# A change to a kernel

A Trainium2 kernel in raw Bass. Each change is traced through the code before it is run; then its result is given, and at the end why.

## The inputs

From the reference program:

~~~python
kernel_name = 'mk_seq_preln_d1_jaxref_r8_1cd66c'
~~~

The reference program's inputs, by name, type and shape:

~~~text
L0_attn_x: float32 [16, 256, 128]
L0_attn_Wq: float32 [8, 128, 128]
L0_attn_bq: float32 [8, 128]
L0_attn_Wk: float32 [8, 128, 128]
L0_attn_bk: float32 [8, 128]
L0_attn_Wv: float32 [8, 128, 128]
L0_attn_bv: float32 [8, 128]
L0_attn_Wo: float32 [8, 128, 128]
L0_attn_bo: float32 [8, 128]
L0_attn_g1: float32 [8, 128]
L0_attn_be1: float32 [8, 128]
L0_attn_g2: float32 [8, 128]
L0_attn_be2: float32 [8, 128]
L0_attn_W1: float32 [8, 128, 512]
L0_attn_c1: float32 [8, 512]
L0_attn_W2: float32 [8, 512, 128]
L0_attn_c2: float32 [8, 128]
L0_attn_gf: float32 [128]
L0_attn_bef: float32 [128]
L0_ffn_gamma: float32 [128]
L0_ffn_beta: float32 [128]
L0_ffn_router_w: float32 [8, 128]
L0_ffn_W1: float32 [8, 128, 512]
L0_ffn_W2: float32 [8, 512, 128]
~~~

## The kernel

This version passes the check below. Parts that the changes do not touch are left out, as marked.

~~~python
from contextlib import ExitStack
import numpy as np
import concourse.bass as bass
from concourse import mybir
F32 = mybir.dt.float32
F32R = mybir.dt.float32r
ALU = mybir.AluOpType
ACT = mybir.ActivationFunctionType
AX = mybir.AxisListType
P = 128
LAYERS = 8
EXPERTS = 8
HEADS, HEAD = 16, 8
FF = 4
HALVES = 8
T = 4
# ... lines 17 to 23 stand in the diff
KVW = P + HEADS
VW = P + 2
C_GIN, C_BIN = 0, 8
# ... lines 27 to 33 left out
R_G1, R_B1, R_C2 = 3, 4, 5
R_BK = 6
def wait(eng, sem, count):
    if not isinstance(count, int) or count > 0:
        eng.wait_ge(sem, count)
# ... lines 39 to 42 left out
def upto(l, s, h, per=1, base=0):
    return l * (HALVES * per) + per * (2 * s + h + 1 + base)
def build(nc, x, rows, cols, wqkv, wo, w1, w2, router, out):
    ctx = ExitStack()
    with ctx:
        def sb(name, shape, dt=F32):
            return ctx.enter_context(nc.sbuf_tensor(name, shape, dt))
        def sem(name):
            return ctx.enter_context(nc.semaphore(name))
        bank = [ctx.enter_context(nc.psum_tensor("ps01", [P, 2, 512], F32)),
                ctx.enter_context(nc.psum_tensor("ps23", [P, 2, 512], F32)),
                ctx.enter_context(nc.psum_tensor("ps45", [P, 2, 512], F32)),
                ctx.enter_context(nc.psum_tensor("ps67", [P, 2, 512], F32))]
        def ps(b):
            return bank[b // 2][:, b % 2, :]
        x_all = sb("x_all", [P, HALVES, T, P])
        res_a = sb("res_a", [P, HALVES, T, P])
        xt_hi = sb("xt_hi", [P, HALVES, N], F32R)
        xt_lo = sb("xt_lo", [P, HALVES, N], F32R)
        ident = sb("ident", [P, P])
        mask = sb("mask", [P, KVW])
# ... lines 64 to 70 stand in the diff
        bq_one = sb("bq_one", [P, LAYERS])
        raw_qkv = sb("raw_qkv", [P, QKV])
        raw_w1 = sb("raw_w1", [P, N])
# ... lines 74 to 80 left out
        this_w2 = sb("this_w2", [P, FF, P])
        other_w2 = sb("other_w2", [P, FF, P])
# ... lines 83 to 86 left out
        eq = [sb(f"eq{h}", [P, N]) for h in two]
        qt = [sb(f"qt{h}", [P, N]) for h in two]
        kt = [sb(f"kt{h}", [P, T, P]) for h in two]
        ek = [sb(f"ek{h}", [P, T, P]) for h in two]
# ... lines 91 to 94 left out
        att = [sb(f"att{h}", [P, T, P]) for h in two]
# ... lines 96 to 101 left out
        hid = [sb(f"hid{h}", [P, FF, N]) for h in two]
        stat = [sb(f"stat{i}", [P, T, 6]) for i in range(NORMS)]
        mv = [sb(f"mv{i}", [P, T, 2]) for i in range(NORMS)]
        var = [sb(f"var{i}", [P, T]) for i in range(NORMS)]
        rstd = [sb(f"rstd{i}", [P, T]) for i in range(NORMS)]
        shift = [sb(f"shift{i}", [P, T]) for i in range(NORMS)]
        r_raw = sb("r_raw", [P, EXPERTS])
        r_sc = sb("r_sc", [P, EXPERTS])
# ... lines 110 to 120 stand in the diff
        col_in, row_in, router_in = sem("col_in"), sem("row_in"), sem("router_in")
        raw_in = sem("raw_in")
        qkv_in, wo_in, w1_in, w2_in = sem("qkv_in"), sem("wo_in"), sem("w1_in"), sem("w2_in")
        out_done = sem("out_done")
        pool_passed, act_passed, dve_passed, sp_passed = (sem(n) for n in ("pool_passed", "act_passed", "dve_passed", "sp_passed"))
        const_step, const_done, rows_summed = sem("const_step"), sem("const_done"), sem("rows_summed")
# ... lines 127 to 130 left out
        q_mm, kvp_mm, kvm_mm, att_mm, attt_mm = (sem(n) for n in ("q_mm", "kvp_mm", "kvm_mm", "att_mm", "attt_mm"))
# ... lines 132 to 138 left out
        s2_done, stat2_done, mv2_done, x2_done, xt_lo_done = (sem(n) for n in ("s2_done", "stat2_done", "mv2_done", "x2_done", "xt_lo_done"))
        var1_done, pow1_done, rstd1_done = sem("var1_done"), sem("pow1_done"), sem("rstd1_done")
        var2_done, pow2_done, rstd2_done = sem("var2_done"), sem("pow2_done"), sem("rstd2_done")
        resf_mul, resf_done, resa_mul, resa_done = (sem(n) for n in ("resf_mul", "resf_done", "resa_mul", "resa_done"))
        three_ = range(3)
        f_mv = [sem(f"f_mv{k}") for k in three_]
        f_var = [sem(f"f_var{k}") for k in three_]
        f_pow = [sem(f"f_pow{k}") for k in three_]
        f_rstd = [sem(f"f_rstd{k}") for k in three_]
        f_norm = [sem(f"f_norm{k}") for k in three_]
        f_stat, f_gain, f_offset, f_sum, acc_done = (sem(n) for n in ("f_stat", "f_gain", "f_offset", "f_sum", "acc_done"))
        ft_mm, xn_hi, xn_lo = sem("ft_mm"), sem("xn_hi"), sem("xn_lo")
        r_prep, rb_mm, rb_done, r_mm, r_sub, r_ex, r_step, gate_done = (
            sem(n) for n in ("r_prep", "rb_mm", "rb_done", "r_mm", "r_sub", "r_ex", "r_step", "gate_done"))
        e_scaled, e_split, eb_mm, eb_done = sem("e_scaled"), sem("e_split"), sem("eb_mm"), sem("eb_done")
# ... lines 154 to 157 left out
        comb = [sem(f"comb{k}") for k in two]
        def first_norm(u):
            return hid[u % 2][:, u // 2, :].rearrange("p (t n) -> p t n", t=T)
# ... lines 161 to 166 stand in the diff
        def _(sp):
            def load_raw(l):
                if not isinstance(l, int) or l > 0:
# ... lines 170 to 174 left out
            def set_qkv(l):
                wait_apart(sp, qkv_split, l * 8 + 8, sp_passed)
                wait_apart(sp, kvp_mm, upto(l, -1, 1), sp_passed)
# ... lines 178 to 181 left out
            def set_w1(l):
                wait_apart(sp, w1_split, l * 8 + 8, sp_passed)
                wait_apart(sp, w1_mm, upto(l, -1, 1, per=FF), sp_passed)
# ... lines 185 to 193 left out
            sp.dma_start(x_all[:, 0], x[0]).then_inc(x_in[0], 16)
            sp.dma_start(col[:, :], cols).then_inc(col_in, 16)
            load_raw(0)
            sp.dma_start(x_all[:, 1], x[1]).then_inc(x_in[1], 16)
# ... lines 198 to 216 left out
            for e in range(EXPERTS):
                if e == 0:
                    wait(sp, w1_scaled, LAYERS * 8)
                    wait(sp, bias_mm, LAYERS * 8)
                else:
                    wait(sp, e_scaled, e)
                    wait(sp, eb_mm, e)
                sp.dma_start(raw_w1[:, :], w1[LAYERS + e]).then_inc(raw_in, 16)
                if e == 1:
                    wait(sp, w2_mm, upto(LAST, SLOTS - 1, 1))
                if e >= 2:
                    wait(sp, down_mm[e % 2], HALVES * (e // 2))
                sp.dma_start(w2_set[e % 2][:, :, :],
                             w2[LAYERS + e].rearrange("(c p) n -> p c n", p=P)).then_inc(w2e_in[e % 2], 16)
            for u in range(HALVES):
                wait(sp, comb[1], HALVES * (EXPERTS // 2 - 1) + u + 1)
                sp.dma_start(out[u], res_a[:, u]).then_inc(out_done, 16)
            sp.wait_ge(out_done, 16 * HALVES)
        @block.gpsimd
        def _(pool):
# ... lines 237 to 243 stand in the diff
                g.memset(v[h][:, :, P:VW], 1.0).then_inc(const_step, 1)
            pool.wait_ge(const_step, 7)
            g.affine_select(out=ident[:, :], in_=ident[:, :], compare_op=ALU.not_equal, fill=1.0, base=0,
                            pattern=[[-1, P]], channel_multiplier=1).then_inc(const_step, 1)
            same = mask[:, 0:P].rearrange("p (a b) -> p a b", b=HEAD)
            g.affine_select(out=same, in_=same, compare_op=ALU.is_ge, fill=0.0, base=0,
                            pattern=[[-HEAD, HEADS], [0, HEAD]], channel_multiplier=1).then_inc(const_step, 1)
# ... lines 251 to 263 stand in the diff
                wait_apart(pool, raw_in, l * 32 + 32, pool_passed)
                wait_apart(pool, qkv_split, l * 8, pool_passed)
                wait_apart(pool, boff_done, l * 8, pool_passed)
# ... lines 267 to 269 left out
                g.tensor_scalar(scaled_qkv[:, :], raw_qkv[:, :], gain[:, 0:1], 0.0,
                                ALU.mult, ALU.add).then_inc(qkv_scaled, 8)
                wait_apart(pool, bias_mm, l * 8, pool_passed)
                g.tensor_scalar(boff[:, :], ones[:, :], gain[:, 1:2], 0.0,
                                ALU.mult, ALU.add).then_inc(boff_done, 8)
            def split_qkv(l):
                wait_apart(pool, qkv_scaled, l * 8 + 8, pool_passed)
                wait_apart(pool, qkv_in, l * 16, pool_passed)
                g.tensor_scalar(next_qkv[:, 0, :], scaled_qkv[:, :], 1.0, 0.0, ALU.mult, ALU.add).then_inc(qkv_split, 4)
                wait_apart(pool, qkv_split, l * 8 + 4, pool_passed)
                g.tensor_tensor(next_qkv[:, 1, :], scaled_qkv[:, :], next_qkv[:, 0, :].bitcast(F32),
                                ALU.subtract).then_inc(qkv_split, 4)
            def scale_w1(l):
# ... lines 283 to 286 left out
                g.tensor_scalar(scaled_w1[:, :], raw_w1[:, :], gain1[:, :], 0.0,
                                ALU.mult, ALU.add).then_inc(w1_scaled, 8)
            def hi_w1(l):
                wait_apart(pool, w1_scaled, l * 8 + 8, pool_passed)
                wait_apart(pool, w1_in, l * 16, pool_passed)
                g.tensor_scalar(next_w1[:, 0, :], scaled_w1[:, :], 1.0, 0.0, ALU.mult, ALU.add).then_inc(w1_split, 4)
# ... lines 293 to 325 left out
            def resid_a(l, s, h, lw):
                scale_resid(l, s, h, lw)
                offset_resid(l, s, h, lw)
            def scale_resid(l, s, h, lw):
                u = (2 * s + h) % HALVES
                wait_apart(pool, x2_done, upto(l, s, h, base=8), pool_passed)
                wait_apart(pool, s1_done, upto(l, s, h), pool_passed)
                g.tensor_tensor(res_a[:, u], s2[h][:, :, :], rows_of(R_GIN, lw), ALU.mult).then_inc(resa_mul, 1)
            def offset_resid(l, s, h, lw):
                u = (2 * s + h) % HALVES
                wait_apart(pool, resa_mul, upto(l, s, h), pool_passed)
                g.tensor_tensor(res_a[:, u], res_a[:, u], rows_of(R_BIN, lw), ALU.add).then_inc(resa_done, 1)
# ... lines 338 to 347 left out
            def prep_expert(e, until_scaled=None):
                dst = w1_set[e % 2]
                if until_scaled is not False:
                    wait(pool, raw_in, 32 * LAYERS + 16 * (e + 1))
                    wait(pool, w1_split, LAYERS * 8)
                    wait(pool, e_split, 2 * e)
                    g.tensor_scalar(scaled_w1[:, :], raw_w1[:, :], col[:, C_GAMMA:C_GAMMA + 1], 0.0,
                                    ALU.mult, ALU.add).then_inc(e_scaled, 1)
                if until_scaled:
                    return
                wait(pool, e_scaled, e + 1)
                if e == 0:
                    wait(pool, w1_in, LAYERS * 16)
                elif e == 1:
                    wait(pool, w1_mm, upto(LAST, SLOTS - 1, 1, per=FF))
                else:
                    wait(pool, up_mm[e % 2], FF * HALVES * (e // 2))
                g.tensor_scalar(dst[:, 0, :], scaled_w1[:, :], 1.0, 0.0, ALU.mult, ALU.add).then_inc(e_split, 1)
                wait(pool, e_split, 2 * e + 1)
                g.tensor_tensor(dst[:, 1, :], scaled_w1[:, :], dst[:, 0, :].bitcast(F32),
                                ALU.subtract).then_inc(e_split, 1)
            def start(u):
                inv_std(2 + u, mv2_done, var2_done, pow2_done, rstd2_done, u + 1)
            def start_resid(u):
                pool.wait_ge(x2_done, u + 1)
                g.tensor_tensor(res_a[:, u], first_norm(u), rows_of(R_BIN, 0), ALU.add).then_inc(resa_done, 1)
# ... lines 374 to 383 left out
            hi_w1(0)
            lo_w1(0)
            sum_rows(0)
# ... lines 387 to 392 stand in the diff
                lw2 = l if s >= 2 else l - 1
                if p1:
# ... lines 395 to 398 left out
                if s == 1:
                    if not last:
# ... lines 401 to 403 left out
                elif s == 2:
                    if not last:
# ... lines 406 to 410 left out
                if p2:
                    inv_std2(l, s - 2, 0)
                    scale_resid(l, s - 2, 0, lw2 + 1)
                    inv_std2(l, s - 2, 1)
                    offset_resid(l, s - 2, 0, lw2 + 1)
                    resid_a(l, s - 2, 1, lw2 + 1)
                if s == 0:
                    sum_rows(l + 1)
                elif s == 1:
                    wait_apart(pool, rows_summed, l * 8 + 16, pool_passed)
                    if not last:
                        split_qkv(l + 1)
                elif s == 2:
                    if not last:
# ... lines 425 to 430 stand in the diff
                for s in range(SLOTS):
# ... lines 432 to 488 stand in the diff
            for e in range(3, EXPERTS):
                prep_expert(e)
        @block.scalar
        def _(act):
# ... lines 493 to 496 left out
            def phi_q(l, s, h):
# ... lines 498 to 501 left out
                a.activation(eq[h][:, :], ps(3 * h), ACT.Relu, bias=bq_neg[:, bass.ds(l, 1)], scale=-1.0).then_inc(q_rel, 1)
                wait(act, q_rel, upto(l, s, h))
                a.activation(eq[h][:, :], eq[h][:, :], ACT.Exp, scale=-1.0).then_inc(q_exp, 1)
            def phi_k(l, s, h):
                wait(act, kt_done, upto(l, s, h))
                wait(act, k_done, upto(l, s - 1, h))
                a.activation(ek[h][:, :, :], kt[h][:, :, :], ACT.Relu, scale=-1.0).then_inc(k_rel, 1)
                wait(act, k_rel, upto(l, s, h))
                a.activation(ek[h][:, :, :], ek[h][:, :, :], ACT.Exp, scale=-1.0).then_inc(k_exp, 1)
            def split_x1(l, s, h):
                wait(act, t1_mm, upto(l, s, h))
                wait(act, w1_mm, upto(l, s - 1, h, per=FF))
                a.activation(x1_hi[h][:, :], ps(7 if h == 0 else 0), ACT.Copy).then_inc(x1_hi_done, 1)
            def gelu(l, s, h, lw):
                if isinstance(l, int) and l == 0:
                    wait(act, resa_done, HALVES)
# ... lines 518 to 532 left out
            def scale_rows(i, src, dst, tile_sem):
                for t in range(T):
                    ins = a.activation(dst[:, t, :], src[:, t, :], ACT.Identity, bias=shift[i][:, t:t + 1],
                                       scale=rstd[i][:, t:t + 1])
                ins.then_inc(tile_sem, 1)
# ... lines 538 to 554 left out
            def slot(l, s, first, last):
# ... lines 556 to 583 left out
                if p2:
# ... lines 585 to 587 left out
                    if not (last and s >= 2):
# ... lines 589 to 592 left out
                load_table(ACT.Exp, 1, exp_table, l * SLOTS + s)
            act.wait_ge(const_done, 1)
            for s in range(SLOTS):
                slot(0, s, True, False)
            with act.Fori(1, LAST) as l:
                for s in range(SLOTS):
                    slot(l, s, False, False)
            for s in range(SLOTS):
# ... lines 601 to 614 stand in the diff
                    a.activation(hid[buf][:, c, :], ps(c), ACT.Silu,
                                 bias=e_bias[:, bass.ds(r * 2 + k, 1), c]).then_inc(up_done[k], 1)
            norm1(LAST, 3, 0)
            norm1(LAST, 3, 1)
            split_x1(LAST, 3, 0)
# ... lines 620 to 653 stand in the diff
                for u in range(HALVES):
                    if u == 0 and k == 0:
# ... lines 656 to 661 left out
            with act.Fori(1, EXPERTS // 2) as r:
                silu_sweep(r, 0)
                silu_sweep(r, 1)
# ... lines 665 to 670 stand in the diff
                ins.then_inc(stats, 1)
                wait_apart(dve, stats, count, dve_passed)
                for t in range(T):
                    ins = d.bn_aggr(mv[i][:, t, :], stat[i][:, t, :])
                ins.then_inc(mvs, 1)
            def keys_values(l, s, h):
                wait(dve, kvp_mm, upto(l, s, h))
                wait(dve, kvm_mm, upto(l, s - 1, h))
                for half in two:
                    b = (1, 4)[h] + half
                    src = ps(b).rearrange("p (t n) -> p t n", t=2)
                    bias = row[:, bass.ds(l, 1), R_BK:R_BK + 2, :]
                    ins = d.tensor_tensor(kt[h][:, 2 * half:2 * half + 2, :], src[:, :, 0:P],
                                          bias[:, 0, 0:1, :].to_broadcast([P, 2, P]), ALU.add)
                ins.then_inc(kt_done, 1)
                for half in two:
                    b = (1, 4)[h] + half
                    src = ps(b).rearrange("p (t n) -> p t n", t=2)
# ... lines 689 to 692 left out
            def queries(l, s, h):
                wait(dve, q_exp, upto(l, s, h))
                wait(dve, att_mm, upto(l, s - 1, h))
                d.scalar_tensor_tensor(out=qt[h][:, :], in0=ps(3 * h), scalar=bq_one[:, bass.ds(l, 1)],
                                       in1=eq[h][:, :], op0=ALU.add, op1=ALU.max).then_inc(qt_done, 1)
            def keys(l, s, h):
                wait(dve, k_exp, upto(l, s, h))
                d.scalar_tensor_tensor(out=kt[h][:, :, :], in0=kt[h][:, :, :], scalar=1.0,
                                       in1=ek[h][:, :, :], op0=ALU.add, op1=ALU.max).then_inc(k_done, 1)
            def mask_kv(l, s, h):
                wait(dve, kvm_mm, upto(l, s, h))
                wait(dve, att_mm, upto(l, s - 1, h))
                src = ps(1 + h).rearrange("p (q n) -> p q n", q=2)
# ... lines 706 to 710 left out
            def attend(l, s, h):
                wait(dve, att_mm, upto(l, s, h))
                wait(dve, attt_mm, upto(l, s - 1, h))
                src = bank[h][:, :, 0:2 * KVW].rearrange("p b (t n) -> p b t n", t=2)
# ... lines 715 to 750 left out
            def moments2(l, s, h):
                wait(dve, s2_done, upto(l, s, h))
                wait(dve, rstd2_done, upto(l, s - 1, h, base=8))
                moments(2 + h, s2[h], stat2_done, mv2_done, upto(l, s, h, base=8))
            def lo_xt(l, s, h, b=None):
                u = (2 * s + h) % HALVES
                wait(dve, xt_hi_done, upto(l, s, h, base=8))
                d.tensor_tensor(xt_lo[:, u], ps(4 + h if b is None else b), xt_hi[:, u].bitcast(F32), ALU.subtract).then_inc(xt_lo_done, 1)
            def biases(l):
# ... lines 760 to 766 left out
                d.scalar_tensor_tensor(out=bq_neg[:, bass.ds(l, 1)], in0=b[:, 256:257], scalar=-1.0, in1=bq,
                                       op0=ALU.mult, op1=ALU.subtract)
                d.scalar_tensor_tensor(out=bq_one[:, bass.ds(l, 1)], in0=b[:, 256:257], scalar=1.0, in1=bq,
                                       op0=ALU.add, op1=ALU.add)
                d.tensor_tensor(c1, b[:, 260:260 + FF], c1, ALU.add).then_inc(bias_done, 8)
            def start(u):
                dve.wait_ge(x_in[u], 16)
                moments(2 + u, x_all[:, u], stat2_done, mv2_done, u + 1)
# ... lines 775 to 778 left out
            start_lo(0)
            start_lo(1)
# ... lines 781 to 786 stand in the diff
                    wait(dve, bias_done, l * 8 + 8)
                if p1:
# ... lines 789 to 798 left out
                if p2:
                    add_res2(l, s - 2, 1, last)
# ... lines 801 to 816 left out
                    moments2(l, s - 2, 1)
                if p2 and not (last and s >= 2):
# ... lines 819 to 824 stand in the diff
                    start_lo(6)
                    start_lo(7)
                if p2 and not (last and s >= 2):
                    lo_xt(l, s - 2, 1)
                if s == 2 and not last:
                    biases(l + 1)
                if s == 2 and last:
                    dve.wait_ge(eb_mm, 1)
                    d.tensor_copy(r_bias[:, :], ps(1)[:, 0:EXPERTS]).then_inc(rb_done, 1)
                    d.tensor_copy(e_bias[:, 0, :], ps(1)[:, 260:260 + FF]).then_inc(eb_done, 1)
            for s in range(SLOTS):
                slot(0, s, True, False)
            with dve.Fori(1, LAST) as l:
                for s in range(SLOTS):
# ... lines 839 to 903 stand in the diff
                    ins = d.scalar_tensor_tensor(
                        out=res_a[:, u, t, :], in0=ps(b)[:, t * P:(t + 1) * P],
                        scalar=gate[:, bass.ds(r * 2 + k, 1), T * u + t], in1=res_a[:, u, t, :],
                        op0=ALU.mult, op1=ALU.add)
# ... lines 908 to 949 stand in the diff
            combine(0, 1, HALVES - 1, 5)
            def combine_sweep(r, k, last=False):
                for u in range(HALVES):
                    if u == 0:
                        wait(dve, comb[1 - k], r * HALVES + (HALVES if k == 1 else 0))
                    combine(r, k, u, 4 + u % 2)
                    if u == 3 and not last:
                        wait(dve, eb_mm, r * 2 + (k + 2))
                        d.tensor_copy(e_bias[:, bass.ds(r * 2 + (k + 1), 1), :],
                                      ps(6)[:, 0:FF].unsqueeze(1)).then_inc(eb_done, 1)
            with dve.Fori(1, EXPERTS // 2 - 1) as r:
# ... lines 961 to 965 left out
        def _(pe):
            t_ = nc.tensor
            def three(out_, a_hi, a_lo, b_hi, b_lo):
                t_.matmul(out_, a_hi, b_hi, start=True, stop=False)
                t_.matmul(out_, a_hi, b_lo, start=False, stop=False)
                return t_.matmul(out_, a_lo, b_hi, start=False, stop=True)
            def project(l, s, h, first, last):
# ... lines 973 to 976 left out
                if h == 1:
                    wait(pe, s2_done, upto(l, s - 2, 0))
                three(ps(3 * h), this_qkv[:, 0, 0:P], this_qkv[:, 1, 0:P], xt_hi[:, u], xt_lo[:, u]).then_inc(q_mm, 1)
# ... lines 980 to 1009 left out
            def flip(b, src):
                for t in range(T):
                    ins = t_.transpose(ps(b)[:, t * P:(t + 1) * P], src[:, t, :], ident[:, :])
                return ins
# ... lines 1014 to 1077 left out
            def expert_bias(e, b, at):
                wait(pe, raw_in, 32 * LAYERS + (e * 16 + 16))
                for c in range(FF):
                    ins = t_.matmul(ps(b)[:, at + c:at + c + 1], raw_w1[:, c * P:(c + 1) * P],
                                    col[:, C_BETA:C_BETA + 1], start=True, stop=True)
                ins.then_inc(eb_mm, 1)
# ... lines 1084 to 1094 left out
            def slot(l, s, first, last):
# ... lines 1096 to 1135 left out
                if s == 2 and last:
                    router_bias()
                    expert_bias(0, 1, 260)
            for s in range(SLOTS):
                slot(0, s, True, False)
            with pe.Fori(1, LAST) as l:
                for s in range(SLOTS):
                    slot(l, s, False, False)
            for s in range(SLOTS):
                slot(LAST, s, False, True)
            ff_down(LAST, 2, 1, LAST)
            flip_x1(LAST, 3, 0, tail=True)
            flip_x1(LAST, 3, 1, tail=True)
            ff_up(LAST, 3, 0, LAST)
# ... lines 1150 to 1162 stand in the diff
                w = w1_set[k]
                for c in range(FF):
                    chunk = slice(c * P, (c + 1) * P)
                    if isinstance(r, int) and r == 0:
                        wait(pe, up_done[1 - k], FF * (u - 1 + k) + c + 1)
                    elif u > 0:
                        wait(pe, up_done[k], r * (FF * HALVES) + (FF * (u - 1) + c + 1))
                    else:
                        wait(pe, up_done[1 - k], r * (FF * HALVES) + (FF * HALVES * k - FF + c + 1))
                    three(ps(c), w[:, 0, chunk], w[:, 1, chunk], xt_hi[:, u], xt_lo[:, u]).then_inc(up_mm[k], 1)
            def down(r, k, u, buf, b):
                if u == 0:
                    wait(pe, w2e_in[k], r * 16 + 16)
                wait(pe, up_done[k], r * (FF * HALVES) + FF * (u + 1))
                for t in range(T):
                    for c in range(FF):
# ... lines 1179 to 1205 stand in the diff
                down(0, 0, u, 0, 4)
            def sweep(r, k, last=False):
                for u in range(HALVES):
                    if u == 0:
                        wait(pe, e_split, r * 4 + (2 * k + 2))
                    up(r, k, u)
                    if u == 0:
                        prev = (r - 1, 1) if k == 0 else (r, 0)
                        wait(pe, comb[prev[1]], prev[0] * HALVES + (HALVES - 2))
                        down(prev[0], prev[1], HALVES - 1, 1, 5)
                    else:
                        if u <= 2:
                            if k == 0 and u == 1:
                                wait(pe, comb[0], r * HALVES)
                            wait(pe, comb[1 - k], r * HALVES + (HALVES * k - HALVES + HALVES - 2 + u))
                        else:
                            wait(pe, comb[k], r * HALVES + (u - 2))
                        down(r, k, u - 1, (u - 1) % 2, 4 + (u - 1) % 2)
                    if u == 3 and not last:
                        wait(pe, eb_done, r * 2 + (k + 1))
                        expert_bias(r * 2 + (k + 1), 6, 0)
            with pe.Fori(1, EXPERTS // 2 - 1) as r:
                sweep(r, 0)
                sweep(r, 1)
            sweep(EXPERTS // 2 - 1, 0)
            sweep(EXPERTS // 2 - 1, 1, last=True)
            wait(pe, comb[1], (EXPERTS // 2 - 1) * HALVES + HALVES - 2)
# ... lines 1233 to 1266 left out
~~~

## The check

Each version is built for the chip and then run in the instruction-level simulator with its race detector on. The run must end, and the outputs must be finite and agree with the reference within bounds. A version can fail by a data race, a semaphore race, a deadlock, NaN or inf, wrong values, a read of memory that it has not written, or a refusal by the build. The simulator fills memory that was never written with NaN and refuses most reads of bytes that still belong to an earlier tile.

## Change 1, to the kernel above

~~~diff
--- before.py
+++ after.py
@@ -17,7 +17,7 @@
 N = T * P
 SLOTS = HALVES // 2
 QKV = 3 * P
-NORMS = 10
+NORMS = 4 + 3 * HALVES
 EPS = 1e-5
 DEN_EPS = 1e-6
 INV_TEMP = 1.0 / 1.5
@@ -64,7 +64,7 @@
         neg_half = sb("neg_half", [P, T])
         ones = sb("ones", [P, P])
         warm = sb("warm", [P, 2])
-        tri = sb("tri", [P, EXPERTS, EXPERTS])
+        order = sb("order", [P, EXPERTS])
         row = sb("row", [P, LAYERS + 1, ROWS, P])
         col = sb("col", [P, C_END])
         bq_neg = sb("bq_neg", [P, LAYERS])
@@ -110,11 +110,11 @@
         r_hi = sb("r_hi", [P, EXPERTS], F32R)
         r_lo = sb("r_lo", [P, EXPERTS], F32R)
         r_bias = sb("r_bias", [P, EXPERTS])
-        ex = sb("ex", [P, T, EXPERTS])
-        mx = sb("mx", [P, T])
-        gt = sb("gt", [P, T, EXPERTS, EXPERTS])
-        ge = sb("ge", [P, T, EXPERTS, EXPERTS])
-        rank = sb("rank", [P, T, EXPERTS])
+        ex = sb("ex", [P, 2 * T, EXPERTS])
+        rest = sb("rest", [P, 2 * T, EXPERTS])
+        mx, total = sb("mx", [P, 2 * T]), sb("total", [P, 2 * T])
+        key = sb("key", [P, 2 * T, EXPERTS])
+        best = [sb(f"best{k}", [P, 2 * T, EXPERTS]) for k in range(2)]
         gate = sb("gate", [P, EXPERTS, HALVES * T])
         e_bias = sb("e_bias", [P, EXPERTS, FF])
         x_in = [sem(f"x_in{u}") for u in range(HALVES)]
@@ -161,6 +161,14 @@
         LAST = LAYERS - 1
         w1_set = [next_w1, this_w1]
         w2_set = [other_w2, this_w2]
+        def final_set(k, u):
+            return 4 + k * HALVES + u
+        def token_major(x):
+            return x[:, :].rearrange("p (t n) -> p t n", t=T)
+        def outer_rows(u):
+            return (ek[0][:, :, :], ek[1][:, :, :], token_major(eq[0]), token_major(eq[1]))[u % 4]
+        def expert_rows(u):
+            return (att[0][:, :, :], att[1][:, :, :], token_major(qt[0]), token_major(qt[1]))[u % 4]
         START_BANK = (4, 5, 6, 7, 6, 7, 4, 5)
         block = ctx.enter_context(nc.Block())
         @block.sync
@@ -237,7 +245,7 @@
             g = nc.gpsimd
             g.memset(ident[:, :], 0.0).then_inc(const_step, 1)
             g.memset(mask[:, :], 1.0).then_inc(const_step, 1)
-            g.memset(tri[:, :, :], 1.0).then_inc(const_step, 1)
+            g.memset(order[:, :], 1.0).then_inc(const_step, 1)
             g.memset(ones[:, :], 1.0).then_inc(const_step, 1)
             g.memset(neg_half[:, :], -0.5).then_inc(const_step, 1)
             for h in two:
@@ -251,13 +259,14 @@
             memb = mask[:, P:KVW]
             g.affine_select(out=memb, in_=memb, compare_op=ALU.is_ge, fill=0.0, base=0,
                             pattern=[[-HEAD, HEADS]], channel_multiplier=1).then_inc(const_step, 1)
-            g.affine_select(out=tri[:, :, :], in_=tri[:, :, :], compare_op=ALU.is_gt, fill=0.0, base=0,
-                            pattern=[[1, EXPERTS], [-1, EXPERTS]], channel_multiplier=0).then_inc(const_step, 1)
-            pool.wait_ge(const_step, 11)
+            pool.wait_ge(const_step, 10)
             g.affine_select(out=same, in_=same, compare_op=ALU.is_ge, fill=0.0, base=HEAD - 1,
                             pattern=[[HEAD, HEADS], [0, HEAD]], channel_multiplier=-1).then_inc(const_step, 1)
             g.affine_select(out=memb, in_=memb, compare_op=ALU.is_ge, fill=0.0, base=HEAD - 1,
                             pattern=[[HEAD, HEADS]], channel_multiplier=-1).then_inc(const_step, 1)
+            for e in range(EXPERTS):
+                ins = g.memset(order[:, e:e + 1], float(EXPERTS - e))
+            ins.then_inc(const_step, 1)
             pool.wait_ge(const_step, 13)
             g.memset(var[0][:, :], 0.0).then_inc(const_done, 1)
             def scale_qkv(l):
@@ -387,6 +396,18 @@
             wait(pool, rows_summed, 8)
             for u in range(HALVES):
                 start_resid(u)
+            def final_inv(k, u):
+                i = final_set(k, u)
+                pool.wait_ge(f_mv[k], u + 1)
+                if k > 0:
+                    g.tensor_scalar(shift[i][:, :], mv[i][:, :, 0], -1.0, 0.0, ALU.mult, ALU.add)
+                g.tensor_scalar(var[i][:, :], mv[i][:, :, 1], 1.0, EPS, ALU.mult, ALU.add).then_inc(f_var[k], 1)
+                pool.wait_ge(f_var[k], u + 1)
+                g.tensor_tensor(rstd[i][:, :], var[i][:, :], neg_half[:, :],
+                                ALU.pow).then_inc(f_pow[k] if k > 0 else f_rstd[k], 1)
+                if k > 0:
+                    pool.wait_ge(f_pow[k], u + 1)
+                    g.tensor_tensor(shift[i][:, :], shift[i][:, :], rstd[i][:, :], ALU.mult).then_inc(f_rstd[k], 1)
             def slot(l, s, first, last):
                 p1, p2 = not first or s >= 1, not first or s >= 2
                 lw1 = l if s >= 1 else l - 1
@@ -425,6 +446,14 @@
                         hi_w1(l + 1)
                     else:
                         prep_expert(0, until_scaled=False)
+                if last and s == 3:
+                    final_inv(0, 0)
+                    final_inv(0, 1)
+                if last and s >= 1:
+                    for u in range(3 * s - 3, min(3 * s, HALVES)):
+                        g.tensor_tensor(x_all[:, u], x_all[:, u],
+                                        row[:, LAYERS, R_B1:R_B1 + 1, :].to_broadcast([P, T, P]),
+                                        ALU.add).then_inc(f_offset, 1)
             for s in range(SLOTS):
                 slot(0, s, True, False)
             with pool.Fori(1, LAST) as l:
@@ -432,57 +461,42 @@
                     slot(l, s, False, False)
             for s in range(SLOTS):
                 slot(LAST, s, False, True)
-            def final_inv(k, u):
-                i = 4 + 2 * k + u % 2
-                pool.wait_ge(f_mv[k], u + 1)
-                wait(pool, f_norm[k], u - 1)
-                g.tensor_scalar(shift[i][:, :], mv[i][:, :, 0], -1.0, 0.0, ALU.mult, ALU.add)
-                g.tensor_scalar(var[i][:, :], mv[i][:, :, 1], 1.0, EPS, ALU.mult, ALU.add).then_inc(f_var[k], 1)
-                pool.wait_ge(f_var[k], u + 1)
-                g.tensor_tensor(rstd[i][:, :], var[i][:, :], neg_half[:, :], ALU.pow).then_inc(f_pow[k], 1)
-                pool.wait_ge(f_pow[k], u + 1)
-                g.tensor_tensor(shift[i][:, :], shift[i][:, :], rstd[i][:, :], ALU.mult).then_inc(f_rstd[k], 1)
-            def stack_norm(u):
-                final_inv(0, u)
-                i = 4 + u % 2
-                pool.wait_ge(f_rstd[0], u + 1)
-                wait(pool, f_sum, u - 1)
-                for t in range(T):
-                    ins = g.tensor_scalar(kt[u % 2][:, t, :], res_a[:, u, t, :], rstd[i][:, t:t + 1],
-                                          shift[i][:, t:t + 1], ALU.mult, ALU.add)
-                ins.then_inc(f_norm[0], 1)
             def start_output(u):
                 pool.wait_ge(f_norm[1], u + 1)
-                g.tensor_tensor(res_a[:, u], x_all[:, u], ek[u % 2][:, :, :], ALU.add).then_inc(acc_done, 1)
+                g.tensor_tensor(res_a[:, u], x_all[:, u], outer_rows(u), ALU.add).then_inc(acc_done, 1)
             inv_std1(LAST, 3, 0)
             inv_std1(LAST, 3, 1)
-            stack_norm(0)
             resid_f(LAST, 3, 0, LAST)
+            final_inv(1, 0)
             inv_std2(LAST, 2, 0)
+            scale_resid(LAST, 2, 0, LAYERS)
             inv_std2(LAST, 2, 1)
             resid_f(LAST, 3, 1, LAST)
-            resid_a(LAST, 2, 0, LAYERS)
+            final_inv(1, 1)
+            final_inv(2, 0)
+            offset_resid(LAST, 2, 0, LAYERS)
+            final_inv(2, 1)
             resid_a(LAST, 2, 1, LAYERS)
-            final_inv(1, 0)
-            stack_norm(1)
             inv_std2(LAST, 3, 0)
-            resid_a(LAST, 3, 0, LAYERS)
+            scale_resid(LAST, 3, 0, LAYERS)
+            prep_expert(1)
             start_output(0)
-            final_inv(2, 0)
-            final_inv(1, 1)
-            stack_norm(2)
-            prep_expert(1)
+            start_output(1)
             inv_std2(LAST, 3, 1)
+            offset_resid(LAST, 3, 0, LAYERS)
             resid_a(LAST, 3, 1, LAYERS)
-            start_output(1)
+            final_inv(0, 2)
+            final_inv(0, 3)
+            final_inv(1, 2)
+            final_inv(2, 2)
+            start_output(2)
             for u in range(HALVES):
+                if u + 4 < HALVES:
+                    final_inv(0, u + 4)
                 if u + 3 < HALVES:
-                    stack_norm(u + 3)
-                if u + 2 < HALVES:
-                    final_inv(1, u + 2)
-                    start_output(u + 2)
-                if u + 1 < HALVES:
-                    final_inv(2, u + 1)
+                    final_inv(1, u + 3)
+                    final_inv(2, u + 3)
+                    start_output(u + 3)
                 if u == 3:
                     prep_expert(2, until_scaled=True)
             prep_expert(2, until_scaled=False)
@@ -601,14 +615,17 @@
                 slot(LAST, s, False, True)
             def sum_norm(u):
                 act.wait_ge(f_rstd[1], u + 1)
-                wait(act, f_mv[2], u - 1)
-                wait(act, acc_done, u - 1)
-                scale_rows(6 + u % 2, x_all[:, u], ek[u % 2], f_norm[1])
+                wait(act, acc_done, u - 3)
+                wait(act, f_mv[2], u - 3)
+                scale_rows(final_set(1, u), x_all[:, u], outer_rows(u), f_norm[1])
             def expert_norm(u):
                 act.wait_ge(f_rstd[2], u + 1)
                 act.wait_ge(f_norm[1], u + 1)
-                wait(act, ft_mm, u - 1)
-                scale_rows(8 + u % 2, ek[u % 2], att[u % 2], f_norm[2])
+                wait(act, ft_mm, u - 3)
+                scale_rows(final_set(2, u), outer_rows(u), expert_rows(u), f_norm[2])
+            def split_rows(u):
+                act.wait_ge(ft_mm, u + 1)
+                a.activation(xt_hi[:, u], ps(6), ACT.Copy).then_inc(xn_hi, 1)
             def silu(r, k, u, buf):
                 for c in range(FF):
                     wait_apart(act, up_mm[k], r * (FF * HALVES) + (FF * u + c + 1), act_passed)
@@ -620,34 +637,39 @@
             split_x1(LAST, 3, 1)
             gelu(LAST, 3, 0, LAST)
             norm2(LAST, 2, 0)
+            sum_norm(0)
             norm2(LAST, 2, 1)
             gelu(LAST, 3, 1, LAST)
-            sum_norm(0)
+            sum_norm(1)
+            expert_norm(0)
             norm2(LAST, 3, 0)
-            expert_norm(0)
-            sum_norm(1)
+            expert_norm(1)
+            split_rows(0)
+            split_rows(1)
             norm2(LAST, 3, 1)
             act.wait_ge(eb_done, 1)
             for u in range(HALVES):
-                act.wait_ge(ft_mm, u + 1)
-                if u == 0:
-                    wait(act, kvp_mm, upto(LAST, SLOTS - 1, 1))
-                a.activation(xt_hi[:, u], ps(6), ACT.Copy).then_inc(xn_hi, 1)
+                if u % 2 == 0:
+                    act.wait_ge(r_sub, u // 2 + 1)
+                    a.activation(ex[:, :, :], ex[:, :, :], ACT.Exp, scale=INV_TEMP).then_inc(r_ex, 1)
+                if 1 <= u < HALVES - 2:
+                    expert_norm(u + 2)
                 if u == 0:
                     wait(act, w2_mm, upto(LAST, 3, 1))
                 else:
                     act.wait_ge(down_mm[0], u)
                 silu(0, 0, u, 0)
-                if u + 2 < HALVES:
-                    sum_norm(u + 2)
-                act.wait_ge(r_sub, u + 1)
-                a.activation(ex[:, :, :], ex[:, :, :], ACT.Exp, scale=INV_TEMP).then_inc(r_ex, 1)
-                if u + 1 < HALVES:
-                    expert_norm(u + 1)
                 if u == 0:
                     act.wait_ge(eb_done, 2)
                 wait(act, down_mm[1], u)
                 silu(0, 1, u, 1)
+                if u == 0:
+                    sum_norm(2)
+                    expert_norm(2)
+                if u + 2 < HALVES:
+                    split_rows(u + 2)
+                if u + 3 < HALVES:
+                    sum_norm(u + 3)
             def silu_sweep(r, k):
                 wait(act, eb_done, r * 2 + (k + 1))
                 before = (lambda n: r * HALVES + (n - HALVES)) if k == 0 else (lambda n: r * HALVES + n)
@@ -665,6 +687,7 @@
         @block.vector
         def _(dve):
             d = nc.vector
+            stats = [0]
             def moments(i, src, stats, mvs, count):
                 for t in range(T):
                     ins = d.bn_stats(stat[i][:, t, :], src[:, t, :])
@@ -781,6 +804,19 @@
             biases(0)
             for u in range(4, HALVES):
                 start(u)
+            def final_moments(k, u, src):
+                i = final_set(k, u)
+                for t in range(T):
+                    ins = d.bn_stats(stat[i][:, t, :], src[:, t, :])
+                stats[0] += 1
+                ins.then_inc(f_stat, 1)
+                dve.wait_ge(f_stat, stats[0])
+                for t in range(T):
+                    ins = d.bn_aggr(mv[i][:, t, :], stat[i][:, t, :])
+                ins.then_inc(f_mv[k], 1)
+            def stack_moments(u):
+                wait(dve, resa_done, upto(LAST, 0, u, base=8))
+                final_moments(0, u, res_a[:, u])
             def slot(l, s, first, last):
                 p1, p2 = not first or s >= 1, not first or s >= 2
                 if s == 0:
@@ -819,6 +855,9 @@
                     lo_xt(l, s - 2, 0)
                 if p1:
                     add_res2(l, s - 1, 0, last)
+                if last and s == 3:
+                    stack_moments(0)
+                    stack_moments(1)
                 add_res1(l, s, 0)
                 add_res1(l, s, 1)
                 if first and s == 0:
@@ -839,65 +878,61 @@
                     slot(l, s, False, False)
             for s in range(SLOTS):
                 slot(LAST, s, False, True)
-            stats = [0]
-            def final_moments(k, u, src):
-                i = 4 + 2 * k + u % 2
-                wait(dve, f_rstd[k], u - 1)
+            def outer_residual(u):
+                i = final_set(0, u)
+                dve.wait_ge(f_rstd[0], u + 1)
+                dve.wait_ge(f_offset, u + 1)
+                y = kt[u % 2]
                 for t in range(T):
-                    ins = d.bn_stats(stat[i][:, t, :], src[:, t, :])
-                stats[0] += 1
-                ins.then_inc(f_stat, 1)
-                dve.wait_ge(f_stat, stats[0])
+                    ins = d.scalar_tensor_tensor(out=y[:, t, :], in0=res_a[:, u, t, :], scalar=mv[i][:, t, 0:1],
+                                                 in1=row[:, LAYERS, R_G1, :], op0=ALU.subtract, op1=ALU.mult)
+                ins.then_inc(f_gain, 1)
+                dve.wait_ge(f_gain, u + 1)
                 for t in range(T):
-                    ins = d.bn_aggr(mv[i][:, t, :], stat[i][:, t, :])
-                ins.then_inc(f_mv[k], 1)
-            def stack_moments(u):
-                wait(dve, resa_done, upto(LAST, 0, u, base=8))
-                final_moments(0, u, res_a[:, u])
-            def outer_residual(u):
-                y = kt[u % 2]
-                dve.wait_ge(f_norm[0], u + 1)
-                d.tensor_tensor(y[:, :, :], y[:, :, :], row[:, LAYERS, R_G1:R_G1 + 1, :].to_broadcast([P, T, P]),
-                                ALU.mult).then_inc(f_gain, 1)
-                dve.wait_ge(f_gain, u + 1)
-                d.tensor_tensor(y[:, :, :], y[:, :, :], row[:, LAYERS, R_B1:R_B1 + 1, :].to_broadcast([P, T, P]),
-                                ALU.add).then_inc(f_offset, 1)
-                dve.wait_ge(f_offset, u + 1)
-                d.tensor_tensor(x_all[:, u], y[:, :, :], x_all[:, u], ALU.add).then_inc(f_sum, 1)
+                    ins = d.scalar_tensor_tensor(out=x_all[:, u, t, :], in0=y[:, t, :], scalar=rstd[i][:, t:t + 1],
+                                                 in1=x_all[:, u, t, :], op0=ALU.mult, op1=ALU.add)
+                ins.then_inc(f_sum, 1)
                 dve.wait_ge(f_sum, u + 1)
                 final_moments(1, u, x_all[:, u])
             def expert_moments(u):
                 dve.wait_ge(f_norm[1], u + 1)
-                final_moments(2, u, ek[u % 2])
+                final_moments(2, u, outer_rows(u))
+            def lo_rows(u):
+                dve.wait_ge(xn_hi, u + 1)
+                d.tensor_tensor(xt_lo[:, u], ps(6), xt_hi[:, u].bitcast(F32), ALU.subtract).then_inc(xn_lo, 1)
             steps = [0]
             def link(ins):
                 steps[0] += 1
                 ins.then_inc(r_step, 1)
                 dve.wait_ge(r_step, steps[0])
-            def logits(u):
-                dve.wait_ge(r_mm, u + 1)
-                link(d.tensor_tensor(ex[:, :, :], ps(7)[:, 0:T * EXPERTS].rearrange("p (t e) -> p t e", t=T),
-                                     r_bias[:, :].unsqueeze(1).to_broadcast([P, T, EXPERTS]), ALU.add))
+            def logits(p):
+                dve.wait_ge(r_mm, p + 1)
+                link(d.tensor_tensor(ex[:, :, :], ps(7)[:, 0:2 * T * EXPERTS].rearrange("p (t e) -> p t e", t=2 * T),
+                                     r_bias[:, :].unsqueeze(1).to_broadcast([P, 2 * T, EXPERTS]), ALU.add))
                 link(d.tensor_reduce(mx[:, :], ex[:, :, :], AX.X, ALU.max))
-                d.tensor_tensor(ex[:, :, :], ex[:, :, :], mx[:, :].unsqueeze(2).to_broadcast([P, T, EXPERTS]),
+                d.tensor_tensor(ex[:, :, :], ex[:, :, :], mx[:, :].unsqueeze(2).to_broadcast([P, 2 * T, EXPERTS]),
                                 ALU.subtract).then_inc(r_sub, 1)
-            def routing(u):
-                dve.wait_ge(r_ex, u + 1)
-                e_j = ex[:, :, :].unsqueeze(2).to_broadcast([P, T, EXPERTS, EXPERTS])
-                e_e = ex[:, :, :].unsqueeze(3).to_broadcast([P, T, EXPERTS, EXPERTS])
-                d.tensor_tensor(gt[:, :, :, :], e_j, e_e, ALU.is_gt)
-                link(d.tensor_tensor(ge[:, :, :, :], e_j, e_e, ALU.is_equal))
-                flat = ge[:, :, :, :].rearrange("p t a b -> p t (a b)")
-                link(d.tensor_tensor(flat, flat, tri[:, :, :].rearrange("p a b -> p (a b)").unsqueeze(1)
-                                     .to_broadcast([P, T, EXPERTS * EXPERTS]), ALU.mult))
-                link(d.tensor_tensor(gt[:, :, :, :], gt[:, :, :, :], ge[:, :, :, :], ALU.add))
-                d.tensor_reduce(rank[:, :, :], gt[:, :, :, :], AX.X, ALU.add)
-                link(d.tensor_reduce(mx[:, :], ex[:, :, :], AX.X, ALU.add))
-                link(d.reciprocal(mx[:, :], mx[:, :]))
-                link(d.scalar_tensor_tensor(out=rank[:, :, :], in0=rank[:, :, :], scalar=2.0, in1=ex[:, :, :],
-                                            op0=ALU.is_lt, op1=ALU.mult))
-                d.tensor_tensor(gate[:, :, T * u:T * u + T].rearrange("p e t -> p t e"), rank[:, :, :],
-                                mx[:, :].unsqueeze(2).to_broadcast([P, T, EXPERTS]), ALU.mult).then_inc(gate_done, 1)
+            def over_experts(x):
+                return x[:, :].unsqueeze(2).to_broadcast([P, 2 * T, EXPERTS])
+            def choose(src, k):
+                link(d.tensor_reduce(mx[:, :], src[:, :, :], AX.X, ALU.max))
+                link(d.tensor_tensor(key[:, :, :], src[:, :, :], over_experts(mx), ALU.is_equal))
+                link(d.tensor_tensor(key[:, :, :], key[:, :, :],
+                                     order[:, :].unsqueeze(1).to_broadcast([P, 2 * T, EXPERTS]), ALU.mult))
+                link(d.tensor_reduce(mx[:, :], key[:, :, :], AX.X, ALU.max))
+                link(d.tensor_tensor(best[k][:, :, :], key[:, :, :], over_experts(mx), ALU.is_equal))
+            def routing(p):
+                dve.wait_ge(r_ex, p + 1)
+                choose(ex, 0)
+                link(d.scalar_tensor_tensor(out=rest[:, :, :], in0=best[0][:, :, :], scalar=-2.0, in1=ex[:, :, :],
+                                            op0=ALU.mult, op1=ALU.add))
+                choose(rest, 1)
+                d.tensor_reduce(total[:, :], ex[:, :, :], AX.X, ALU.add)
+                link(d.tensor_tensor(best[0][:, :, :], best[0][:, :, :], best[1][:, :, :], ALU.add))
+                link(d.reciprocal(total[:, :], total[:, :]))
+                link(d.tensor_tensor(best[0][:, :, :], best[0][:, :, :], ex[:, :, :], ALU.mult))
+                d.tensor_tensor(gate[:, :, 2 * T * p:2 * T * p + 2 * T].rearrange("p e t -> p t e"), best[0][:, :, :],
+                                over_experts(total), ALU.mult).then_inc(gate_done, 1)
             def combine(r, k, u, b):
                 wait(dve, down_mm[k], r * HALVES + (u + 1))
                 for t in range(T):
@@ -908,42 +943,50 @@
                 ins.then_inc(comb[k], 1)
             moments1(LAST, 3, 0)
             moments1(LAST, 3, 1)
-            stack_moments(0)
             add_res2(LAST, 2, 1, True)
+            outer_residual(0)
             lo_x1(LAST, 3, 0)
             lo_x1(LAST, 3, 1)
             moments2(LAST, 2, 0)
             moments2(LAST, 2, 1)
-            outer_residual(0)
-            stack_moments(1)
+            outer_residual(1)
+            expert_moments(0)
             add_res2(LAST, 3, 0, True)
+            expert_moments(1)
             moments2(LAST, 3, 0)
-            expert_moments(0)
-            outer_residual(1)
             stack_moments(2)
             add_res2(LAST, 3, 1, True)
             moments2(LAST, 3, 1)
+            lo_rows(0)
+            lo_rows(1)
+            dve.wait_ge(eb_mm, 2)
+            d.tensor_copy(e_bias[:, 1, :], ps(5)[:, 0:FF]).then_inc(eb_done, 1)
             for u in range(HALVES):
-                dve.wait_ge(xn_hi, u + 1)
-                d.tensor_tensor(xt_lo[:, u], ps(6), xt_hi[:, u].bitcast(F32), ALU.subtract).then_inc(xn_lo, 1)
+                if u % 2 == 0:
+                    logits(u // 2)
                 if u == 0:
-                    dve.wait_ge(eb_mm, 2)
-                    d.tensor_copy(e_bias[:, 1, :], ps(5)[:, 0:FF]).then_inc(eb_done, 1)
-                if u + 3 < HALVES:
-                    stack_moments(u + 3)
-                if u + 2 < HALVES:
-                    outer_residual(u + 2)
+                    stack_moments(3)
+                if u + 4 < HALVES:
+                    stack_moments(u + 4)
+                if u % 2 == 0:
+                    routing(u // 2)
+                if u == 0:
+                    outer_residual(2)
                 if u >= 1:
                     dve.wait_ge(comb[0], u)
                     combine(0, 1, u - 1, 5)
-                logits(u)
-                if u + 1 < HALVES:
-                    expert_moments(u + 1)
+                if u + 3 < HALVES:
+                    outer_residual(u + 3)
+                if u == 0:
+                    expert_moments(2)
+                if u + 2 < HALVES:
+                    lo_rows(u + 2)
+                if u + 3 < HALVES:
+                    expert_moments(u + 3)
                 if u == HALVES - 1:
                     dve.wait_ge(eb_mm, 3)
                     d.tensor_copy(e_bias[:, 2, :], ps(6)[:, 0:FF]).then_inc(eb_done, 1)
-                routing(u)
-                dve.wait_ge(gate_done, u + 1)
+                dve.wait_ge(gate_done, u // 2 + 1)
                 dve.wait_ge(acc_done, u + 1)
                 combine(0, 0, u, 4)
             dve.wait_ge(comb[0], HALVES)
@@ -1150,13 +1193,17 @@
             ff_up(LAST, 3, 1, LAST)
             ff_down(LAST, 3, 0, LAST)
             ff_down(LAST, 3, 1, LAST)
-            def norm_and_route(u):
-                pe.wait_ge(xn_lo, u + 1)
+            def flip_rows(u):
+                pe.wait_ge(f_norm[2], u + 1)
+                wait(pe, xn_lo, u)
+                flip(6, expert_rows(u)).then_inc(ft_mm, 1)
+            def route(p):
+                pe.wait_ge(xn_lo, 2 * p + 2)
                 pe.wait_ge(rb_done, 1)
-                wait(pe, r_sub, u)
-                for t in range(T):
-                    tile = slice(t * P, (t + 1) * P)
-                    ins = three(ps(7)[:, t * EXPERTS:(t + 1) * EXPERTS], xt_hi[:, u, tile], xt_lo[:, u, tile],
+                wait(pe, r_sub, p)
+                for j in range(2 * T):
+                    u, tile = 2 * p + j // T, slice(j % T * P, (j % T + 1) * P)
+                    ins = three(ps(7)[:, j * EXPERTS:(j + 1) * EXPERTS], xt_hi[:, u, tile], xt_lo[:, u, tile],
                                 r_hi[:, :], r_lo[:, :])
                 ins.then_inc(r_mm, 1)
             def up(r, k, u):
@@ -1179,27 +1226,26 @@
                         ins = t_.matmul(ps(b)[:, t * P:(t + 1) * P], hid[buf][:, c, t * P:(t + 1) * P],
                                         w2_set[k][:, c, :], start=c == 0, stop=c == FF - 1)
                 ins.then_inc(down_mm[k], 1)
+            pe.wait_ge(s2_done, upto(LAST, 3, 1))
+            flip_rows(0)
+            flip_rows(1)
+            expert_bias(1, 5, 0)
             for u in range(HALVES):
-                pe.wait_ge(f_norm[2], u + 1)
-                if u == 0:
-                    pe.wait_ge(s2_done, upto(LAST, 3, 1))
-                wait(pe, xn_lo, u)
-                flip(6, att[u % 2]).then_inc(ft_mm, 1)
+                if u % 2 == 0:
+                    route(u // 2)
                 if u >= 1:
                     wait(pe, comb[1], u - 1)
                     down(0, 1, u - 1, 1, 5)
                 if u == 0:
-                    expert_bias(1, 5, 0)
-                pe.wait_ge(xn_lo, u + 1)
-                if u == 0:
                     pe.wait_ge(e_split, 2)
                 up(0, 0, u)
-                norm_and_route(u)
-                if u == HALVES - 1:
-                    expert_bias(2, 6, 0)
                 if u == 0:
                     pe.wait_ge(e_split, 4)
                 up(0, 1, u)
+                if u + 2 < HALVES:
+                    flip_rows(u + 2)
+                if u == HALVES - 1:
+                    expert_bias(2, 6, 0)
                 wait(pe, comb[0], u)
                 if u == 0:
                     pe.wait_ge(eb_done, 2)
~~~

### Trace

1. The hunks in order.
   - `NORMS` goes from 10 to 28.
   - `tri` becomes `order`.
   - The routing buffers are rebuilt for 8 rows (`ex`, `rest`, `mx`, `total`, `key`, `best`).
   - Helpers `final_set`, `outer_rows` (ek0, ek1, eq0, eq1) and `expert_rows` (att0, att1, qt0, qt1) are added.
   - Pool: `const_step` sequence, `final_inv`, `f_offset` adds into `x_all`, new tail order.
   - ACT: `sum_norm`, `expert_norm`, `split_rows`, new order; the `kvp_mm` wait is removed.
   - DVE: moments moved into slot 3, two-step `outer_residual`, `lo_rows`, pairwise `logits`/`routing`.
   - PE: `flip_rows` on bank 6, `route(p)` on bank 7, `expert_bias(1, 5, 0)` ahead of the loop.

2. Space. Each stat set costs 96+32+16+16+16 = 176 B, so 18 more add 3168 B. The old routing buffers took 256+128+16+1024+1024+128 = 2576 B. The new ones take 32+256+256+32+32+256+512 = 1376 B. Net growth is about 2 KB per partition. The full total cannot be formed, because allocations are left out.

3. Constants. Seven memsets meet `wait_ge(const_step, 7)`. The selects on `ident`, `same` and `memb` give 10, which is the new wait. Two more selects plus the last `order` memset give 13. `order[:, e]` ends as 8-e, and its first fill is ordered by the wait for 7.

4. Is `x_all` offset once for every half? `range(3*s-3, min(3*s, 8))` gives 0-2, 3-5 and 6-7, eight increments. The start-up readers come no later than the first slot of layer 0. DVE waits `f_offset, u + 1` before reading. `(res - mean) * g`, then `* rstd + (x + b)`, equals the old expression. `mv` as a scalar is read only after `f_rstd[0]`, which follows `f_mv[0]`.

5. Slot 3 of LAST. `stack_moments(0)` waits `resa_done` 56+1+8 = 65 and `stack_moments(1)` waits 66, both produced in pool slot 2. Pool's `final_inv(0, ...)` stands at the end of its slot, so nothing DVE needs earlier in slot 3 lies behind it. The list `stats = [0]` is defined first, and the parameter of `moments` shadows it harmlessly.

6. Does the pre-loop tail form a cycle?
   - Pool `final_inv(1,0)` needs DVE `outer_residual(0)`, whose `f_rstd[0]` came from slot 3.
   - ACT `sum_norm(0)` then runs, and DVE `expert_moments(0)` frees `final_inv(2,0)`.
   - `final_inv(2,1)` needs `expert_moments(1)`, behind `add_res2(LAST,3,0)`. Pool has already issued `resid_f(LAST,3,0)`, `scale_resid(LAST,2,0)` and `offset_resid(LAST,2,0)`, and ACT `sum_norm(1)` needs only `f_rstd[1]` 2, already given by `final_inv(1,1)`.
   - PE waits `s2_done` for (3,1), whose DVE producer precedes `lo_rows(0)`. Then flip 0, split 0, lo 0, flip 1 (`xn_lo` 1), split 1, lo 1 follow.
   - ACT reaches `norm2(LAST,3,1)` after `split_rows(1)`. Pool's `inv_std2(LAST,3,1)` waits on none of the later ACT work.

   The printed tail closes. Bodies such as `add_res2` and `ff_up` are left out.

7. Loop u=0.
   - PE did `expert_bias(1,5,0)`, so `eb_mm` is 2 and DVE copies bank 5, then takes `logits(0)` after `route(0)` (`xn_lo` 2).
   - ACT exponentiates at `r_sub` 1. DVE does moments 3 and 4, then routing 0.
   - `outer_residual(2)` needs `final_inv(0,2)`, which follows `resid_a(LAST,3,1)`; its `x2_done` came before the ACT loop.
   - `expert_moments(2)` needs `sum_norm(2)`, after both silus. `e_split` 4 comes from `prep_expert(1)`, already passed on pool.
   - `expert_norm(2)` frees `flip_rows(2)`, `split_rows(2)` and `lo_rows(2)`. `sum_norm(3)` frees `expert_moments(3)`.
   - `down(0,0,0)` follows, and `combine` waits gate 1 and `acc_done` 1.

8. Middle trip, u=2. `route(1)` waits `xn_lo` 4, given by `lo_rows(3)` in DVE trip 1, before that trip's `combine(0,0,1,4)`. `r_sub` 1 protects bank 7. ACT takes `r_sub` 2, then `expert_norm(4)` with `ft_mm` 1, then the silus. `sum_norm(5)` waits `acc_done` 2 and `f_mv[2]` 2, both old. Pool's `final_inv(0,6)` has `stack_moments(6)`, which needs `resa_done` 71, already reached.

9. End. The last `expert_norm(7)`, `split_rows(7)`, `flip_rows(7)` and `lo_rows(7)` fall in trip 5. `route(3)` at u=6 needs `xn_lo` 8, which is met. At u=7 `expert_bias(2,6,0)` writes bank 6, whose last reader `lo_rows(7)` was waited for by `route(3)`. DVE waits `eb_mm` 3 after `combine(0,1,6,5)`, whose `down` PE issues before the bias. No cycle appears.

10. Buffer reuse with period 4. `outer_rows(u-4)` has three readers. Pool's is closed by `wait(act, acc_done, u - 3)`, DVE's by `f_mv[2], u - 3`, and ACT's own by the `ft_mm` wait in `split_rows(u-4)`, since the flip that raises it awaits `f_norm[2]`. `expert_rows(u-4)` is read by the flip, closed by `ft_mm, u - 3`. First use of `eq`, `qt` and `att` is behind `f_rstd`, which follows DVE's attention work. `kt[u % 2]` moves from pool to DVE; `mask_kv` on DVE already waited for `kvm_mm` of LAST, and `f_sum` orders its later reuse.

11. Is the removed `kvp_mm` wait needed before `xt_hi[:, u]` is overwritten? `split_rows` waits `ft_mm`, raised by a PE transpose issued after those projections. The Trainium skill's TensorE page states that MATMULs start and complete in program order, so the wait is implied.

12. Banks. Bank 6 passes from PE to ACT (`ft_mm`), to DVE (`xn_hi`), back to PE (`xn_lo, u`). Bank 5 is first reused by `down(0,1,0,1,5)`, after `eb_done` 2. In bank 7 each `three` group closes before the next opens. The PSUM page says `first_mm` clears bits and not data, so earlier columns survive; 8 groups of 8 columns fill 64 of 512.

13. Routing values. `choose` turns ties into weights 8-e and keeps the largest, the lowest index. `rest` subtracts 2 from the winner, leaving it at most -1 while the others stay at least 0, so the second pick differs. `(b0 + b1) * ex / total` equals the old gate. Columns `8p + j` match `T*u + t`. The unlinked `total` reduce precedes a linked add on the same FIFO engine, whose increment is waited for before `reciprocal` reads. `ex` is rewritten only after routing's linked read of it. `r_ex` and `r_sub` counts run 1 to 4.

14. Weighing. No fault follows from the printed lines. The riskiest new access is ACT writing `outer_rows(u)` over rows still wanted by pool and DVE, closed by `wait(act, acc_done, u - 3)` with `wait(act, f_mv[2], u - 3)`. Residual doubt lies in the unprinted SBUF total and hidden waits in helper bodies. The forecast is that the version passes.

Verdict before the run: it passes the check (chance of passing: 85 in 100).

### Result

The version failed with a data race.

~~~text
PsumBankConflict: PSUM bank conflict (core 0): PE WRITE(ps45) and the earlier DVE READ(ps45) both use PSUM bank 5, partitions 0-31, and nothing orders them: the earlier instruction is DVE instruction #2607 and engine PE is only synchronized with DVE instructions through #2603.
Prior Instruction I-5622 : DVE TensorScalarPtr out=[dt.float32@res_a_set+3456:[[4096, 128], [1, 128]]] in=[dt.float32@ps45_set+896:[[1024, 128], [1, 128]], dt.float32@gate_set+59:[[256, 128], [32, 1]], dt.float32@res_a_set+3456:[[4096, 128], [1, 128]]] op0=AluOpType.mult reverse0=False op1=AluOpType.add reverse1=False apply_transpose=False is_tensor_scalar_addr=False is_scalar_tensor_tensor=True is_tensor_tensor_scan=False negate_second_output=False  update:S[comb1]++1
Current Instruction I-9185 :  PE Matmult wait:S[up_done1]>=R[PE_tmp_9182] out=[dt.float32@ps45_set+512:[[1024, 128], [1, 128]]] in=[dt.float32@this_w2_set:[[512, 128], [1, 128]], dt.float32@hid1_set:[[2048, 128], [1, 128]]] start_tensor_calc=True stop_tensor_calc=False tile_size=(128, 128) tile_position=(0, 0) 
~~~

## Trying a fix

The reader is DVE's last instruction of `combine(0, 1, 6, 5)`: `gate_set+59` is expert 1, column 27, so u = 6, t = 3. The writer reads `hid1` and `this_w2` under a register wait: `down(0, 1, 7, 1, 5)` in `sweep(1, 0)`. Its guard, `prev[0] * HALVES + (HALVES - 2)`, asks for `comb[1]` 6. That fits alternating banks, but the first expert 1 keeps bank 5 for every half, so 7 is needed. Before the change ACT waited `r_sub` 8, raised by `logits(7)` after that combine, ahead of `silu(0, 1, 7, 1)`, whose `up_done[1]` PE awaited. The pairwise `act.wait_ge(r_sub, u // 2 + 1)` ends in trip 6 and loses this. A wait for 7 before PE's loop suffices; the later sweeps alternate and need none. Bank 4's reuse already awaits `comb[0]` 8.

~~~diff
--- before.py
+++ after.py
@@ -1271,4 +1271,5 @@
                         wait(pe, eb_done, r * 2 + (k + 1))
                         expert_bias(r * 2 + (k + 1), 6, 0)
+            wait(pe, comb[1], HALVES - 1)
             with pe.Fori(1, EXPERTS // 2 - 1) as r:
                 sweep(r, 0)
~~~

Count 7 of `comb[1]` comes from the very combine that reads bank 5, so `down(0, 1, 7, 1, 5)` is ordered after it. That combine needs `down_mm[1]` 7, which PE issues in trip 7 before the new wait, and nothing DVE awaits before it comes from later PE work, so no cycle arises. The eighth increment follows the wait. What remains is a later ordering that the old `r_sub` waits also carried, hidden behind this fault. Chance of passing: 88 in 100.

The patched version passed the check.

The run confirms that this wait removes the conflict and that no other fault was hidden behind it; the patched version was not run on a chip. The patch cures the fault but adds some order: the wait also holds back `up(1, 0, 0)`, which uses banks 0 to 3, so its overlap with `combine(0, 1, 6, 5)` is given up. A wait for 7 between that `up` and the `down` in `sweep(1, 0)` would keep it.

## Why change 1 failed

The deciding rule is the message's: a write and an earlier read of one PSUM bank by two engines need an order between them. The Trainium skill's PSUM page agrees: a TensorE write and a VectorE read in one bank and quadrant at once raise `PSUM_COLLISION` and corrupt reads. On a chip the version could end with that error and wrong values if the two accesses overlap (not run). If the matmul writes first, `combine(0, 1, 6, 5)` reads values of half 7 in place of half 6, and no overlap is needed for that. Before the change the order came only through ACT.

The trace in hindsight. The forecast was wrong. Step 12 followed bank 5 only to its first reuse, "`down(0,1,0,1,5)`, after `eb_done` 2", and no step entered `sweep`, whose first trip inherits banks from the rewritten loop. Step 9 placed `combine(0,1,6,5)` but used it only to look for cycles.

The hunk that makes the exponential wait `if u % 2 == 0: act.wait_ge(r_sub, u // 2 + 1)` was read in steps 7, 8 and 13 only for its counts. What else the removed odd-trip waits ordered was not asked.

Listing that, then computing `comb[1] >= 0 * 8 + 6` at r=1 against the seventh `combine` on bank 5, would have shown the gap. PE's waits for `up_done[1]` ahead of the write do not close it, because ACT's trip 7 no longer waits on any DVE event later than the read.

To carry over. When a change makes a per-trip wait less frequent, list the later accesses it ordered through other engines. Then recompute the first waits of the unchanged code after the loop against the last accesses to each PSUM bank or buffer that it reuses.
